# A change to a kernel

A Trainium2 kernel in Tile for eight cores. Each change is traced through the code before it is run; then its result is given, and at the end why.

## The inputs

From the reference program:

~~~python
kernel_name = 'mk_decoder_postln_d1_seqx_r8_4365b9'
~~~

The reference program's inputs, by name, type and shape, before any split over the cores:

~~~text
x: bfloat16 [8, 128, 128]
ctx_1024: bfloat16 [8, 77, 128]
L0_attn_w_qkv: bfloat16 [128, 3072]
L0_attn_w_conv: bfloat16 [16, 1, 13, 1]
L0_attn_w_fc: bfloat16 [1024, 128]
L0_attn_b_fc: bfloat16 [128]
L0_ffn_gate_w: bfloat16 [128, 8]
L0_ffn_w1: bfloat16 [8, 128, 512]
L0_ffn_b1: bfloat16 [8, 512]
L0_ffn_w2: bfloat16 [8, 512, 128]
L0_ffn_b2: bfloat16 [8, 128]
~~~

## The kernel

This version passes the check below.

~~~python
from concourse import mybir
import concourse.bass as bass
from concourse.libnrt import PhysicalAddress
from concourse.replica_groups import get_dma_mask_from_physical, logical_to_physical_core_id
F32 = mybir.dt.float32
F32R = mybir.dt.float32r
BF = mybir.dt.bfloat16
U32 = mybir.dt.uint32
ALU = mybir.AluOpType
ACTF = mybir.ActivationFunctionType
AX = mybir.AxisListType
PSUM = bass.MemoryType.PSUM
ET = mybir.EngineType
def input_shard_spec():
    ax = ("core_a", "core_b", "hbm")
    return {"x": (ax, None, None), "ctx_1024": (ax, None, None)}
def kernel(tc, ins, outs):
    nc = tc.nc
    with tc.tile_pool(name="sb", bufs=1) as sb, tc.tile_pool(name="pv", bufs=1, space=PSUM) as pvp, tc.tile_pool(
        name="ps", bufs=1, space=PSUM
    ) as psp:
        with tc.manual_schedule(engines={ET.PE, ET.DVE, ET.Activation, ET.Pool, ET.SP}):
            body(tc, nc, ins, outs, sb, pvp, psp)
def body(tc, nc, ins, outs, sb, pvp, psp):
    x = ins["x"].rearrange("o t d -> (o t) d")
    ctx = ins["ctx_1024"].rearrange("o t d -> (o t) d")
    wqkv = ins["L0_attn_w_qkv"]
    wconv = ins["L0_attn_w_conv"].rearrange("h a k b -> h (a k b)")
    wfc = ins["L0_attn_w_fc"]
    bfc = ins["L0_attn_b_fc"]
    gate = ins["L0_ffn_gate_w"]
    w1 = ins["L0_ffn_w1"]
    b1 = ins["L0_ffn_b1"]
    w2 = ins["L0_ffn_w2"]
    b2 = ins["L0_ffn_b2"]
    out = outs[0]
    V, S, G, T, Y = nc.vector, nc.scalar, nc.gpsimd, nc.tensor, nc.sync
    def st(shape, dt, name):
        return sb.tile(shape, dt, name=name)
    def ps(shape, name, slot):
        return psp.tile(shape, F32, name=name, tag=slot)
    def q32(k):
        return slice(32 * k, 32 * k + 32)
    def bc4(t):
        return t[:].rearrange("p (o j) -> p o j", o=1).to_broadcast([128, 4, 32])
    def free(later, earlier):
        tc.declare_no_dep(later.ins, earlier.ins, reason="both only read PSUM")
    def row3(ap):
        return ap.rearrange("p (n o) -> p n o", o=1)
    def last_bc(ap, n, k):
        return ap.rearrange("p (n o) -> p n o", o=1).to_broadcast([128, n, k])
    x_sb = st([128, 128], BF, "x_sb")
    Y.dma_start(out=x_sb[:], in_=x[:, :])
    wq = st([128, 1024], BF, "wq")
    S.dma_start(out=wq[:], in_=wqkv[:, 0:1024])
    wc_sb = st([16, 13], BF, "wc_sb")
    Y.dma_start(out=wc_sb[:], in_=wconv[:, :])
    wk = st([128, 1024], BF, "wk")
    Y.dma_start(out=wk[:], in_=wqkv[:, 1024:2048])
    wv = st([128, 1024], BF, "wv")
    Y.dma_start(out=wv[:], in_=wqkv[:, 2048:3072])
    wfc_sb = st([128, 8, 128], BF, "wfc_sb")
    Y.dma_start(out=wfc_sb[:], in_=wfc.rearrange("(c p) o -> p c o", p=128))
    ctx_sb = st([77, 128], BF, "ctx_sb")
    Y.dma_start(out=ctx_sb[:], in_=ctx[:, :])
    bfc_sb = st([1, 128], BF, "bfc_sb")
    Y.dma_start(out=bfc_sb[:], in_=bfc.rearrange("(o d) -> o d", o=1))
    gate_sb = st([128, 8], BF, "gate_sb")
    Y.dma_start(out=gate_sb[:], in_=gate[:, :])
    b1_sb = st([4, 8, 128], BF, "b1_sb")
    Y.dma_start(out=b1_sb[:], in_=b1.rearrange("e (c f) -> c e f", c=4))
    b1r = st([32, 128], BF, "b1r")
    Y.dma_start(out=b1r[:], in_=b1.rearrange("e (c f) -> (e c) f", c=4))
    b2_sb = st([1, 8, 128], BF, "b2_sb")
    Y.dma_start(out=b2_sb[:], in_=b2.rearrange("(o e) d -> o e d", o=1))
    eye3 = st([128, 288], BF, "eye3")
    klBD = st([128, 8, 2, 32], F32, "klBD")
    qlBD = st([128, 8, 128], F32R, "qlBD")
    uBD = st([128, 8, 128], F32R, "uBD")
    onesf = st([1, 128], F32, "onesf")
    V.memset(onesf[:], 1.0)
    wtile = st([128, 512], BF, "wtile")
    V.memset(wtile[:], 0.0)
    nwarm = [0]
    def warm(slot, *cols):
        nwarm[0] += 1
        p = ps([128, 512], f"warm{nwarm[0]}", slot)
        for n in cols:
            T.matmul(p[:, 0:n], lhsT=wtile[:, 0:128], rhs=wtile[:, 0:n], start=True, stop=True)
    V.memset(klBD[:], 0.0)
    V.memset(qlBD[:].bitcast(F32), 0.0)
    G.memset(eye3[:], 0.0)
    G.affine_select(out=eye3[:, 0:128], in_=eye3[:, 0:128], compare_op=ALU.not_equal, fill=1.0, base=0,
                    pattern=[[-1, 128]], channel_multiplier=1)
    G.affine_select(out=eye3[:, 160:288], in_=eye3[:, 160:288], compare_op=ALU.not_equal, fill=1.0, base=-127,
                    pattern=[[1, 128]], channel_multiplier=1)
    V.reduce_max(out=eye3[:, 128:160], in_=eye3[:, 0:128].rearrange("p (m l) -> p m l", l=4), axis=AX.X)
    idf = st([128, 128], F32, "idf")
    V.tensor_copy(idf[:], eye3[:, 0:128])
    iq = st([128, 32], F32, "iq")
    V.reduce_sum(out=iq[:], in_=idf[:].rearrange("p (a b) -> p b a", a=4), axis=AX.X)
    iq35 = st([128, 32], F32, "iq35")
    V.tensor_scalar(iq35[:], iq[:], -3.5, None, ALU.mult)
    iq6 = st([128, 32], F32, "iq6")
    V.tensor_scalar(iq6[:], iq[:], 0.6875, None, ALU.mult)
    i35, i6875 = bc4(iq35), bc4(iq6)
    bones = st([128, 4, 32], F32, "bones")
    qsum = st([128, 4], F32, "qsum")
    V.reduce_sum(out=qsum[:], in_=idf[:].rearrange("p (a b) -> p a b", a=4), axis=AX.X)
    aTI = st([128, 4, 64], F32, "aTI")
    V.tensor_copy(aTI[:, :, 32:64], bc4(iq))
    G.tensor_copy(bones[:], last_bc(qsum[:], 4, 32))
    mhalf = st([128, 1], F32, "mhalf")
    G.memset(mhalf[:], -0.5)
    euler = st([128, 1], F32, "euler")
    G.memset(euler[:], 2.718281828459045)
    idr = st([128, 128], F32R, "idr")
    G.tensor_copy(idr[:], eye3[:, 0:128])
    wpad = st([16, 256], F32, "wpad")
    G.memset(wpad[:], 0.0)
    G.tensor_copy(wpad[:, 121:134], wc_sb[:, ::-1])
    G.tensor_scalar(wpad[:, 127:128], wpad[:, 127:128], 1.0, None, ALU.add)
    wpad_d = nc.dram_tensor("wpad_d", [16, 256], F32)
    Y.dma_start(out=wpad_d[:, :], in_=wpad[:])
    tmat = st([128, 16, 128], F32, "tmat")
    G.memset(uBD[:].bitcast(F32), 0.0)
    cproj = st([128, 128], BF, "cproj")
    ctxP = st([128, 128], BF, "ctxP")
    ctxTr = st([128, 128], F32R, "ctxTr")
    ctxc = st([128, 128], F32R, "ctxc")
    G.tensor_scalar(cproj[:], idf[:], -1.0 / 128, None, ALU.add)
    G.memset(ctxP[:], 0.0)
    G.memset(ctxTr[:].bitcast(F32), 0.0)
    G.memset(ctxc[:].bitcast(F32), 0.0)
    def banks(n, name, bank):
        return pvp.tile([128, n, 512], F32, name=name, tag=name, offset=2048 * bank)
    sim2 = banks(1, "sim2", 0)
    warm("s3", 512, 512, 512, 512)
    xt_ps = ps([128, 288], "xt_ps", "s0")
    T.matmul(xt_ps[:], lhsT=x_sb[:], rhs=eye3[:], start=True, stop=True)
    warm("s3", 512, 512)
    xlhi = st([128, 32], BF, "xlhi")
    V.tensor_copy(xlhi[:], xt_ps[:, 128:160])
    xllo = st([128, 32], BF, "xllo")
    V.tensor_tensor(xllo[:], xt_ps[:, 128:160], xlhi[:], op=ALU.subtract)
    xt = st([128, 128], BF, "xt")
    S.copy(xt[:], xt_ps[:, 0:128])
    xtr = st([128, 128], BF, "xtr")
    S.copy(xtr[:], xt_ps[:, 160:288])
    kl_ps = ps([128, 8, 32], "kl_ps", "s1")
    ql_ps = ps([128, 8, 32], "ql_ps", "s2")
    for p, w in ((ql_ps, wq), (kl_ps, wk)):
        for c in range(8):
            T.matmul(p[:, c, :], lhsT=w[:, c * 128 : (c + 1) * 128], rhs=xlhi[:], start=True, stop=False)
            T.matmul(p[:, c, :], lhsT=w[:, c * 128 : (c + 1) * 128], rhs=xllo[:], start=False, stop=True)
    qlT = st([128, 8, 32], F32, "qlT")
    V.tensor_scalar(qlT[:], ql_ps[:], 1.0 / 32, None, ALU.mult)
    ck0 = S.activation(klBD[0:64, :, 0, :], kl_ps[0:64], ACTF.Copy, scale=0.25)
    ck1 = V.tensor_scalar(klBD[64:128, :, 1, :], kl_ps[64:128], 0.25, None, ALU.mult)
    free(ck1, ck0)
    kT = st([128, 8, 128], F32R, "kT")
    qT = st([128, 8, 128], F32R, "qT")
    v_sb = st([128, 1024], F32R, "v_sb")
    def proj_mm(name, w, rhs, hf, slot):
        p = ps([128, 4, 128], f"{name}{hf}", slot)
        for c in range(4):
            T.matmul(p[:, c, :], lhsT=w[:, (hf * 4 + c) * 128 : (hf * 4 + c + 1) * 128], rhs=rhs, start=True, stop=True)
        return p
    def v_mm(hf, slot):
        p = ps([128, 512], f"v{hf}", slot)
        T.matmul(p[:], lhsT=xt[:], rhs=wv[:, hf * 512 : hf * 512 + 512], start=True, stop=True)
        return p
    k0 = proj_mm("kT", wk, xt[:], 0, "s3")
    for c in range(8):
        T.matmul(sim2[q32(c % 4), 0, (c // 4) * 64 : (c // 4) * 64 + 64], lhsT=qlT[:, c, :],
                 rhs=klBD[:, c].rearrange("p e j -> p (e j)"), start=True, stop=True)
    s2 = sim2[:, 0, 0:128].rearrange("p (g j) -> p g j", j=32)
    mx2 = st([128, 4], F32, "mx2")
    V.tensor_reduce(mx2[:], s2, axis=AX.X, op=ALU.max)
    a_A = st([128, 4, 32], F32, "a_A")
    V.tensor_tensor(a_A[:], s2, last_bc(mx2[:], 4, 32), op=ALU.subtract)
    k1 = proj_mm("kT", wk, xt[:], 1, "s0")
    for e in range(2):
        dst = qlBD[64 * e : 64 * e + 64].rearrange("p (g b) (t e i) -> p g (b t) e i", b=2, t=2, e=2)[:, :, 0::3, e, :]
        S.activation(dst, ql_ps[64 * e : 64 * e + 64].rearrange("p (g b) i -> p g b i", b=2), ACTF.Copy, scale=1.0 / 32)
    S.copy(kT[:, 0:4, :], k0[:])
    S.activation(a_A[:], a_A[:], ACTF.Exp)
    S.copy(kT[:, 4:8, :], k1[:])
    p3 = ps([128, 4, 128], "sim3", "s2")
    def sim3_mm(lo, hi):
        for g in range(lo, hi):
            for b in range(2):
                T.matmul(p3[:, g, :], lhsT=qlBD[:, 2 * g + b, :], rhs=kT[:, 2 * g + b, :], start=b == 0, stop=b == 1)
    sim3_mm(0, 2)
    qp0 = proj_mm("qT", wq, xtr[:], 0, "s3")
    S.copy(qT[:, 0:4, :], qp0[:])
    kl8 = st([128, 8, 64], F32R, "kl8")
    G.tensor_scalar(kl8[:], klBD[:].rearrange("p c e j -> p c (e j)"), 0.125, None, ALU.mult)
    sm2 = st([128, 4], F32, "sm2")
    V.reduce_sum(out=sm2[:], in_=a_A[:], axis=AX.X)
    V.reciprocal(sm2[:], sm2[:])
    an = st([128, 4, 32], F32, "an")
    V.tensor_tensor(an[:], a_A[:], last_bc(sm2[:], 4, 32), op=ALU.mult)
    sim3_mm(2, 4)
    al_ps = ps([128, 256], "al_ps", "s1")
    for r in range(4):
        T.matmul(al_ps[q32(r), 0:128], lhsT=bones[:, r, :], rhs=an[:].rearrange("p g j -> p (g j)"), start=True, stop=True)
    V.transpose(aTI[:, :, 0:32], an[:])
    mine = st([128, 1], F32, "mine")
    V.reduce_max(out=mine[:], in_=al_ps[:, 0:128], axis=AX.X)
    every = st([1, 32], F32, "every")
    with tc.collective(replica_groups=[list(range(8))], shared_outs=[every[:]], sems=1) as cc:
        (recv,) = cc.sems
        inc = cc.remote_dma_broadcast_einops(every[:], mine[0:128:32, :], remote_sem=recv, repeat="R p f -> S f (R p)")
        cc.wait_inc(recv, inc, acquire=[every[:]])
    w1_sb = st([128, 8, 512], BF, "w1_sb")
    w2_sb = st([128, 8, 4, 128], BF, "w2_sb")
    G.tensor_copy(tmat[0:1, :, 0:1], row3(every[:, 0:16]))
    Y.dma_start(out=tmat[:], in_=bass.AP(wpad_d, 0, [[1, 128], [256, 16], [1, 128]]))
    G.tensor_copy(w1_sb[0:1, :, 0:1], row3(every[:, 0:8]))
    G.tensor_copy(w2_sb[0:1, :, 0, 0:1], row3(every[:, 0:8]))
    for hf in range(2):
        e4 = slice(hf * 4, hf * 4 + 4)
        Y.dma_start(out=w1_sb[:, e4, :], in_=w1[e4].rearrange("e d f -> d e f"))
        Y.dma_start(out=w2_sb[:, e4], in_=w2[e4].rearrange("e (c f) o -> f e c o", c=4))
    land = nc.dram_tensor("land", [1024, 128], BF)
    zero = st([128, 1024], BF, "zero")
    G.tensor_copy(zero[0:1, 0:1], every[:, 0:1])
    G.memset(zero[:], 0.0)
    Y.dma_start(out=land[:, :].rearrange("(p a) d -> p (a d)", p=128), in_=zero[:])
    grid = [(r, g) for r in range(4) for g in range(4)]
    ss = banks(4, "ss", 0)
    for r, g in grid:
        T.matmul(ss[q32(g), r, 64:128], lhsT=aTI[q32(r), g, 0:32], rhs=aTI[q32(r), g, :], start=True, stop=True)
    qp1 = proj_mm("qT", wq, xtr[:], 1, "s0")
    S.copy(qT[:, 4:8, :], qp1[:])
    X = st([128, 4, 64], F32, "X0")
    nm3 = st([128, 4], F32, "nm3")
    sm3 = st([128, 4], F32, "sm3")
    a3 = st([128, 4, 128], F32, "a3")
    V.tensor_reduce(nm3[:], p3[:], axis=AX.X, op=ALU.max, negate=True)
    S.copy(X[:, :, 32:64], ss[:, :, 96:128])
    for g in range(4):
        S.activation(a3[:, g, :], p3[:, g, :], ACTF.Exp, bias=nm3[:, g : g + 1], accum_out=sm3[:, g : g + 1])
    T.matmul(al_ps[:, 128:160], lhsT=onesf[:], rhs=every[:], start=True, stop=True)
    p1 = ps([128, 16, 32], "sim1", "s3")
    def sim1_mm(lo, hi):
        for c in range(lo, hi):
            T.matmul(p1[:, 2 * c : 2 * c + 2, :].rearrange("p e j -> p (e j)"), lhsT=qT[:, c, :], rhs=kl8[:, c, :],
                     start=True, stop=True)
    vp0 = v_mm(0, "s0")
    sim1_mm(0, 4)
    al = st([128, 2], F32, "al")
    V.reduce_max(out=al[:, 0:1], in_=al_ps[:, 128:160], axis=AX.X)
    V.reciprocal(al[:, 1:2], al[:, 0:1])
    al = al[:, 1:2]
    Gm = st([128, 4, 32], F32, "G0")
    V.scalar_tensor_tensor(Gm[:], ss[:, :, 64:96], al, i35, op0=ALU.mult, op1=ALU.add)
    V.tensor_scalar(X[:, :, 0:32], ss[:, :, 64:96], al, None, ALU.mult)
    S.copy(v_sb[:, 0:512], vp0[:])
    mx1 = st([128, 16], F32, "mx1")
    a1 = st([128, 16, 32], F32, "a1")
    a3r = st([128, 4, 128], F32R, "a3r")
    a3t = st([128, 4, 128], F32R, "a3t")
    sm1 = st([128, 16], F32, "sm1")
    a1n = st([128, 16, 32], F32, "a1n")
    A = st([128, 4, 128], F32R, "A")
    wfs = st([128, 8], F32, "wfs")
    wff = st([128, 8, 128], F32R, "wff")
    f_B = st([128, 4, 128], F32, "f_B")
    hold = {}
    def a3t_mm(lo, hi):
        if lo == 0:
            hold["a3t"] = ps([128, 4, 128], "a3t_ps", "s2")
        for g in range(lo, hi):
            T.matmul(hold["a3t"][:, g, :], lhsT=a3r[:, g, :], rhs=idr[:], start=True, stop=True)
    def u_mm(lo, hi):
        if lo == 0:
            hold["u"] = ps([128, 8, 64], "u_ps", "s1")
        for c in range(lo, hi):
            T.matmul(hold["u"][:, c, :], lhsT=v_sb[:, c * 128 : (c + 1) * 128],
                     rhs=a3t[:, c // 2, (c % 2) * 64 : (c % 2) * 64 + 64], start=True, stop=True)
    def u_evac(b):
        for e in range(2):
            t = 2 * b + e
            (V.tensor_copy if e else S.copy)(uBD[64 * e : 64 * e + 64, 4 * b : 4 * b + 4, 32 * t : 32 * t + 32],
                                             hold["u"][64 * e : 64 * e + 64, 4 * b : 4 * b + 4, 32 * e : 32 * e + 32])
    def f_mm(lo, hi):
        if lo == 0:
            hold["f"] = ps([128, 4, 128], "pf", "s2")
        for r in range(lo, hi):
            for b in range(2):
                T.matmul(hold["f"][:, r, :], lhsT=uBD[:, r + 4 * b, :], rhs=wff[:, r + 4 * b, :], start=b == 0, stop=b == 1)
    def at_mm(lo, hi):
        if lo == 0:
            hold["at"] = ps([128, 4, 128], "at_ps", "s3")
        for c in range(lo, hi):
            for e in range(2):
                r, g = c % 4, 2 * (c // 4) + e
                T.matmul(hold["at"][q32(r), g, :], lhsT=a1n[:, 2 * c + e, :], rhs=tmat[:, 2 * c + e, :], start=True, stop=True)
    EPSC = (128 * 1e-5) ** 0.5
    c1 = st([128, 129], F32R, "c1")
    c2 = st([128, 129], F32R, "c2")
    onesb = st([1, 128], BF, "onesb")
    ind4 = st([4, 4, 128], BF, "ind4")
    iota8 = st([128, 8], F32, "iota8")
    G.memset(c1[:, 128:129].bitcast(F32), EPSC)
    G.memset(c2[:, 128:129].bitcast(F32), EPSC)
    G.memset(onesb[:], 1.0)
    G.memset(ind4[:], 0.0)
    G.affine_select(out=ind4[:], in_=ind4[:], compare_op=ALU.not_equal, fill=1.0, base=0,
                    pattern=[[-1, 4], [0, 128]], channel_multiplier=1)
    G.iota(iota8[:], pattern=[[1, 8]], base=0, channel_multiplier=0, allow_small_or_imprecise_dtypes=True)
    gatef = st([128, 8], F32, "gatef")
    b1T = st([128, 32], F32, "b1T")
    bs = st([1, 2], F32, "bs")
    bcen = st([1, 128], F32, "bcen")
    def consts(k):
        if k == 0:
            cx_ps = hold["cx"] = ps([128, 512], "cx_ps", "s1")
            T.matmul(cx_ps[:, 0:77], lhsT=ctx_sb[:], rhs=eye3[0:77, 0:77], start=True, stop=True)
            S.copy(ctxP[:, 0:77], cx_ps[:, 0:77])
            V.reduce_sum(out=bs[:, 0:1], in_=bfc_sb[:], axis=AX.X)
            V.tensor_scalar(bs[:, 1:2], bs[:, 0:1], 1.0 / 128, None, ALU.mult)
            G.tensor_scalar(bcen[:], bfc_sb[:], bs[:, 1:2], None, ALU.subtract)
            G.tensor_copy(gatef[:], gate_sb[:])
        elif k == 1:
            cx_ps = hold["cx"]
            T.matmul(cx_ps[0:77, 128:256], lhsT=ctxP[:, 0:77], rhs=cproj[:], start=True, stop=True)
            T.matmul(cx_ps[:, 256:288], lhsT=b1r[:], rhs=eye3[0:32, 0:32], start=True, stop=True)
            S.copy(ctxc[0:77, :], cx_ps[0:77, 128:256])
            S.copy(b1T[:], cx_ps[:, 256:288])
            G.tensor_copy(ctxTr[:, 0:77], ctxP[:, 0:77])
    def c1_init():
        c1_ps = hold["c1"] = ps([128, 128], "c1_ps", "s0")
        T.matmul(c1_ps[:], lhsT=xt[:], rhs=cproj[:], start=True, stop=False)
        T.matmul(c1_ps[:], lhsT=onesf[:], rhs=bcen[:], start=False, stop=False)
    def gapA(it):
        if it == 0:
            sim1_mm(4, 8)
        elif it == 1:
            a3t_mm(0, 4)
        elif it == 2:
            u_mm(0, 3)
        elif it == 3:
            f_mm(0, 1)
        elif it == 4:
            at_mm(0, 2)
        elif it == 5:
            at_mm(6, 8)
            c1_init()
    def gapB(it):
        if it == 0:
            hold["v1"] = v_mm(1, "s0")
            consts(0)
        elif it == 1:
            consts(1)
        elif it == 2:
            u_mm(3, 8)
        elif it == 3:
            f_mm(1, 4)
        elif it == 4:
            at_mm(2, 6)
    def sideS2(it):
        if it == 0:
            V.reciprocal(sm3[:], sm3[:])
            for g in range(4):
                G.tensor_scalar(a3r[:, g, :], a3[:, g, :], sm3[:, g : g + 1], None, ALU.mult)
            V.reduce_max(out=mx1[:], in_=p1[:], axis=AX.X)
        elif it == 1:
            V.tensor_tensor(a1[:], p1[:], last_bc(mx1[:], 16, 32), op=ALU.subtract)
            S.copy(a3t[:], hold["a3t"][:])
        elif it == 2:
            S.activation(a1[:], a1[:], ACTF.Exp)
            S.preload_act_table(ACTF.Gelu_apprx_tanh)
            V.reduce_sum(out=wfs[:, 4:8], in_=wfc_sb[:, 4:8, :], axis=AX.X)
            V.tensor_scalar(wfs[:], wfs[:], 1.0 / 128, None, ALU.mult)
            G.tensor_tensor(wff[:], wfc_sb[:], last_bc(wfs[:], 8, 128), op=ALU.subtract)
        elif it == 3:
            V.reduce_sum(out=sm1[:], in_=a1[:], axis=AX.X)
            V.reciprocal(sm1[:], sm1[:])
            G.tensor_tensor(a1n[:], a1[:], last_bc(sm1[:], 16, 32), op=ALU.mult)
        elif it == 4:
            S.activation(f_B[:], hold["f"][:], ACTF.Copy, scale=al)
    def sideS1(it):
        if it == 1:
            S.copy(v_sb[:, 512:1024], hold["v1"][:])
            V.reduce_sum(out=wfs[:, 0:4], in_=wfc_sb[:, 0:4, :], axis=AX.X)
        elif it == 3:
            u_evac(0)
            u_evac(1)
    for it in range(6):
        last = it == 5
        D = st([128, 4, 32], F32, f"D{it % 2}")
        Tn = st([128, 4, 64], F32, f"Tn{it % 2}")
        Xn = st([128, 4, 64], F32, f"X{(it + 1) % 2}")
        Gn = st([128, 4, 32], F32, f"G{(it + 1) % 2}")
        Gh = st([128, 4, 32], F32, f"Gh{it % 2}")
        lo = 32 if last else 0
        s1 = [banks(2, f"s1a{it}", 0), banks(2, f"s1b{it}", 2)]
        for g, r in grid:
            T.matmul(s1[g // 2][q32(r), g % 2, 0:64], lhsT=Gm[q32(g), r, :], rhs=X[q32(g), r, :], start=True, stop=True)
        if not last:
            V.scalar_tensor_tensor(Gh[:], X[:, :, 0:32], 0.84375, i35, op0=ALU.mult, op1=ALU.add)
        sideS1(it)
        gapA(it)
        def d_evac(k):
            V.scalar_tensor_tensor(D[:, 2 * k : 2 * k + 2], s1[k][:, :, 0:32], 0.25, i6875[:, 0:2], op0=ALU.mult, op1=ALU.add)
        d_evac(0)
        d_evac(1)
        S.copy(Tn[:, 0:2, lo:64], s1[0][:, :, lo:64])
        V.tensor_copy(Tn[:, 2:4, lo:64], s1[1][:, :, lo:64])
        s2 = banks(4, f"s2_{it}", 0)
        for g in range(4):
            for r in range(4):
                T.matmul(s2[q32(g), r, 128 + lo : 192], lhsT=D[q32(r), g, :], rhs=Tn[q32(r), g, lo:64], start=True, stop=True)
        sideS2(it)
        gapB(it)
        if not last:
            V.tensor_tensor(Gn[:], Gh[:], s2[:, :, 128:160], op=ALU.subtract)
        V.scalar_tensor_tensor(Xn[:, :, lo:64], X[:, :, lo:64], 0.84375, s2[:, :, 128 + lo : 192], op0=ALU.mult,
                               op1=ALU.subtract)
        X, Gm = Xn, Gn
    XP = X
    S.copy(A[:], hold["at"][:])
    zf_ps = [banks(2, "zfa", 0), banks(2, "zfb", 2)]
    for g, r in grid:
        T.matmul(zf_ps[g // 2][q32(r), g % 2, 0:128], lhsT=XP[q32(g), r, 32:64], rhs=f_B[q32(g), r, :], start=True, stop=True)
    ZF = st([128, 4, 128], F32R, "ZF")
    V.tensor_copy(ZF[:, 0:2, :], zf_ps[0][:, :, 0:128])
    S.copy(ZF[:, 2:4, :], zf_ps[1][:, :, 0:128])
    c1_ps = hold["c1"]
    for g in range(4):
        T.matmul(c1_ps[:], lhsT=A[:, g, :], rhs=ZF[:, g, :], start=False, stop=g == 3)
    yps = [banks(1, f"y{hf}", hf)[:, 0, :].rearrange("p (e d) -> p e d", e=4) for hf in range(2)]
    hps = {}
    def y_bank(hf):
        T.matmul(yps[hf], lhsT=onesb[:], rhs=b2_sb[:, hf::2, :], start=True, stop=True)
    def h_bank(e, ap, bias):
        hps[e] = ap.rearrange("p (c t) -> p c t", c=4)
        if bias:
            T.matmul(hps[e], lhsT=b1_sb[:, e, :], rhs=ind4[:], start=True, stop=False)
    junk = st([128, 129], F32, "junk")
    ms = st([128, 1], F32, "ms")
    V.tensor_copy(c1[:, 0:128], c1_ps[:])
    S.activation(junk[:], c1[:].bitcast(F32), ACTF.Square, scale=128 ** -0.5, accum_out=ms[:])
    rs1 = st([128, 1], F32, "rs1")
    G.tensor_tensor(rs1[:], ms[:], mhalf[:], op=ALU.pow)
    y_bank(0)
    c1t_ps = ps([128, 128], "c1t_ps", "s1")
    T.matmul(c1t_ps[:], lhsT=c1[:, 0:128], rhs=idr[:], start=True, stop=True)
    y_bank(1)
    c1T = st([128, 128], F32R, "c1T")
    V.tensor_copy(c1T[:], c1t_ps[:])
    h_ps = ps([128, 128], "h_ps", "s3")
    T.matmul(h_ps[:], lhsT=c1T[:], rhs=ctxTr[:], start=True, stop=True)
    h_bank(0, banks(1, "hp0", 2)[:, 0, :], True)
    h_sb = st([128, 128], F32R, "h_sb")
    V.tensor_copy(h_sb[:], h_ps[:])
    dg1 = st([128, 128], F32R, "dg1")
    V.tensor_scalar(dg1[:], idf[:], rs1[:], None, ALU.mult)
    hT_ps = ps([128, 128], "hT_ps", "s3")
    T.matmul(hT_ps[:], lhsT=h_sb[:], rhs=dg1[:], start=True, stop=True)
    ga = st([128, 128], F32R, "ga")
    S.activation(ga[:], hT_ps[:], ACTF.Gelu_apprx_tanh)
    r2_ps = ps([128, 128], "r2_ps", "s2")
    r2t_ps = ps([128, 128], "r2t_ps", "s0")
    T.matmul(r2_ps[:], lhsT=dg1[:], rhs=c1[:, 0:128], start=True, stop=False)
    T.matmul(r2t_ps[:], lhsT=c1[:, 0:128], rhs=dg1[:], start=True, stop=False)
    h_bank(1, banks(1, "hp1", 3)[:, 0, :], True)
    T.matmul(r2_ps[:], lhsT=ga[:], rhs=ctxc[:], start=False, stop=True)
    T.matmul(r2t_ps[:], lhsT=ctxc[:], rhs=ga[:], start=False, stop=True)
    def ln_stats(src, tag):
        bst = st([128, 6], F32, "bst" + tag)
        V.bn_stats(out=bst[:], in_=src)
        bag = st([128, 2], F32, "bag" + tag)
        V.bn_aggr(out=bag[:], in_=bst[:])
        V.tensor_scalar(bag[:, 1:2], bag[:, 1:2], 1e-5, None, ALU.add)
        rs = st([128, 1], F32, "rs" + tag)
        G.tensor_tensor(rs[:], bag[:, 1:2], mhalf[:], op=ALU.pow)
        return bag, rs
    ms2 = st([128, 1], F32, "ms2")
    V.tensor_copy(c2[:, 0:128], r2_ps[:])
    S.activation(junk[:], c2[:].bitcast(F32), ACTF.Square, scale=128 ** -0.5, accum_out=ms2[:])
    S.preload_act_table(ACTF.Gelu)
    rs2 = st([128, 1], F32, "rs2")
    G.tensor_tensor(rs2[:], ms2[:], mhalf[:], op=ALU.pow)
    c2T = st([128, 128], F32, "c2T")
    V.tensor_copy(c2T[:], r2t_ps[:])
    dg2 = st([128, 128], F32R, "dg2")
    V.tensor_scalar(dg2[:], idf[:], rs2[:], None, ALU.mult)
    x2t_ps = ps([128, 128], "x2t_ps", "s3")
    h_bank(2, ps([128, 512], "hp2", "s1")[:], True)
    T.matmul(x2t_ps[:], lhsT=c2[:, 0:128], rhs=dg2[:], start=True, stop=True)
    x2T = st([128, 128], BF, "x2T")
    V.tensor_copy(x2T[:], x2t_ps[:])
    lg_ps = ps([128, 8], "lg_ps", "s2")
    T.matmul(lg_ps[:], lhsT=c2T[:], rhs=gatef[:], start=True, stop=True)
    x2 = st([128, 128], F32, "x2")
    V.tensor_scalar(x2[:], c2[:, 0:128].bitcast(F32), rs2[:], None, ALU.mult)
    lg = st([128, 8], F32, "lg")
    V.tensor_copy(lg[:], lg_ps[:])
    mx8 = st([128, 8], F32, "mx8")
    ix8 = st([128, 8], U32, "ix8")
    V.max(out=mx8[:], in_=lg[:])
    ld = st([128, 8], F32, "ld")
    V.tensor_scalar(ld[:], lg[:], mx8[:, 0:1], rs2[:], ALU.subtract, ALU.mult)
    ee = st([128, 8], F32, "ee")
    G.tensor_tensor(ee[:], euler[:].to_broadcast([128, 8]), ld[:], op=ALU.pow)
    V.max_index(out=ix8[:], in_max=mx8[:], in_values=lg[:])
    ixf = st([128, 1], F32, "ixf")
    V.tensor_copy(ixf[:], ix8[:, 0:1])
    es = st([128, 1], F32, "es")
    V.reduce_sum(out=es[:], in_=ee[:], axis=AX.X)
    ew = st([128, 1], F32, "ew")
    V.reciprocal(ew[:], es[:])
    gt = st([128, 8], F32, "gt")
    V.tensor_scalar(gt[:], iota8[:], ixf[:], ew[:], ALU.is_equal, ALU.mult)
    he = {}
    def w1_mm(e):
        for c in range(4):
            T.matmul(hps[e][:, c, :], lhsT=w1_sb[:, e, c * 128 : (c + 1) * 128], rhs=x2T[:], start=e >= 3,
                     stop=e >= 3 or c == 3)
        he[e] = sb.tile([128, 4, 128], BF, name=f"he{e}")
        if e < 3:
            S.activation(he[e][:], hps[e], ACTF.Gelu)
        else:
            hb = sb.tile([128, 4, 128], F32, name=f"hb{e}")
            V.tensor_tensor(hb[:], hps[e], last_bc(b1T[:, 4 * e : 4 * e + 4], 4, 128), op=ALU.add)
            S.activation(he[e][:], hb[:], ACTF.Gelu)
    acc = [x2]
    def w2_mm(e):
        y = yps[e % 2][:, e // 2, :]
        for c in range(4):
            T.matmul(y, lhsT=he[e][:, c, :], rhs=w2_sb[:, e, c, :], start=False, stop=c == 3, skip_group_check=True)
        nacc = st([128, 128], F32, f"acc{e}")
        V.scalar_tensor_tensor(nacc[:], y, gt[:, e : e + 1], acc[0][:], op0=ALU.mult, op1=ALU.add)
        acc[0] = nacc
    w1_mm(0)
    w1_mm(1)
    w1_mm(2)
    h_bank(3, ps([128, 512], "hp3", "s0")[:], False)
    w1_mm(3)
    w2_mm(0)
    h_bank(4, ps([128, 512], "hp4", "s3")[:], False)
    w1_mm(4)
    w2_mm(1)
    h_bank(5, ps([128, 512], "hp5", "s2")[:], False)
    w1_mm(5)
    w2_mm(2)
    h_bank(6, banks(1, "hp6", 2)[:, 0, :], False)
    w1_mm(6)
    w2_mm(3)
    h_bank(7, banks(1, "hp7", 3)[:, 0, :], False)
    w1_mm(7)
    for e in range(4, 8):
        w2_mm(e)
    bag3, rs3 = ln_stats(acc[0][:], "3")
    o = st([128, 128], BF, "o")
    V.tensor_scalar(o[:], acc[0][:], bag3[:, 0:1], rs3[:], ALU.subtract, ALU.mult)
    with tc.collective(replica_groups=[list(range(8))], shared_outs=[land[:, :]], sems=1) as cc:
        (recv,) = cc.sems
        for arm in tc.SwitchCoreId([ET.Pool]):
            rank = arm.logical % 8
            base = arm.logical - rank
            phys = [logical_to_physical_core_id(base + q, arm.node_id_4) for q in range(8)]
            pa = PhysicalAddress.from_phys(phys[0], node_id=arm.node_id_4)
            masks = [get_dma_mask_from_physical(phys[q], phys[0]) for q in range(8)]
            cc.remote_dma(land[rank * 128 : rank * 128 + 128, :], o[:], remote_sem=recv, pid=pa.pnc, routing_id=pa.rid,
                          dma_engine_mask=masks[rank])
            if rank == 0:
                cc.wait_inc(recv, sum(m.bit_count() for m in masks), acquire=[land[:, :]])
    Y.dma_start(out=out.rearrange("r p f -> (r p) f"), in_=land[:, :])
~~~

## The check

Each version is built for the chip and then run in the instruction-level simulator with its race detector on. The run must end, and the outputs must be finite and agree with the reference within bounds. A version can fail by a data race, a semaphore race, a deadlock, NaN or inf, wrong values, a read of memory that it has not written, or a refusal by the build. The simulator fills memory that was never written with NaN and refuses most reads of bytes that still belong to an earlier tile. Tile gives a tile its slot at its first write; tiles of one tag take their slots in the order in which the code first writes them, while other ready work may be reordered; a deadlock over slots is found when the kernel is built.

## Change 1, to the kernel above

~~~diff
--- before.py
+++ after.py
@@ -63,8 +63,8 @@
     Y.dma_start(out=wfc_sb[:], in_=wfc.rearrange("(c p) o -> p c o", p=128))
     ctx_sb = st([77, 128], BF, "ctx_sb")
     Y.dma_start(out=ctx_sb[:], in_=ctx[:, :])
-    bfc_sb = st([1, 128], BF, "bfc_sb")
-    Y.dma_start(out=bfc_sb[:], in_=bfc.rearrange("(o d) -> o d", o=1))
+    bfc_sb = st([128, 1], BF, "bfc_sb")
+    Y.dma_start(out=bfc_sb[:], in_=bfc.rearrange("(d o) -> d o", o=1))
     gate_sb = st([128, 8], BF, "gate_sb")
     Y.dma_start(out=gate_sb[:], in_=gate[:, :])
     b1_sb = st([4, 8, 128], BF, "b1_sb")
@@ -77,72 +77,85 @@
     klBD = st([128, 8, 2, 32], F32, "klBD")
     qlBD = st([128, 8, 128], F32R, "qlBD")
     uBD = st([128, 8, 128], F32R, "uBD")
-    onesf = st([1, 128], F32, "onesf")
-    V.memset(onesf[:], 1.0)
     wtile = st([128, 512], BF, "wtile")
     V.memset(wtile[:], 0.0)
-    nwarm = [0]
-    def warm(slot, *cols):
-        nwarm[0] += 1
-        p = ps([128, 512], f"warm{nwarm[0]}", slot)
+    def fill(p, *cols):
         for n in cols:
             T.matmul(p[:, 0:n], lhsT=wtile[:, 0:128], rhs=wtile[:, 0:n], start=True, stop=True)
-    V.memset(klBD[:], 0.0)
-    V.memset(qlBD[:].bitcast(F32), 0.0)
+    def warm(name, slot, *cols):
+        fill(ps([128, 512], name, slot), *cols)
     G.memset(eye3[:], 0.0)
     G.affine_select(out=eye3[:, 0:128], in_=eye3[:, 0:128], compare_op=ALU.not_equal, fill=1.0, base=0,
                     pattern=[[-1, 128]], channel_multiplier=1)
     G.affine_select(out=eye3[:, 160:288], in_=eye3[:, 160:288], compare_op=ALU.not_equal, fill=1.0, base=-127,
                     pattern=[[1, 128]], channel_multiplier=1)
+    V.memset(klBD[:], 0.0)
     V.reduce_max(out=eye3[:, 128:160], in_=eye3[:, 0:128].rearrange("p (m l) -> p m l", l=4), axis=AX.X)
+    V.memset(qlBD[:].bitcast(F32), 0.0)
     idf = st([128, 128], F32, "idf")
     V.tensor_copy(idf[:], eye3[:, 0:128])
     iq = st([128, 32], F32, "iq")
-    V.reduce_sum(out=iq[:], in_=idf[:].rearrange("p (a b) -> p b a", a=4), axis=AX.X)
     iq35 = st([128, 32], F32, "iq35")
-    V.tensor_scalar(iq35[:], iq[:], -3.5, None, ALU.mult)
     iq6 = st([128, 32], F32, "iq6")
-    V.tensor_scalar(iq6[:], iq[:], 0.6875, None, ALU.mult)
     i35, i6875 = bc4(iq35), bc4(iq6)
     bones = st([128, 4, 32], F32, "bones")
     qsum = st([128, 4], F32, "qsum")
-    V.reduce_sum(out=qsum[:], in_=idf[:].rearrange("p (a b) -> p a b", a=4), axis=AX.X)
     aTI = st([128, 4, 64], F32, "aTI")
-    V.tensor_copy(aTI[:, :, 32:64], bc4(iq))
-    G.tensor_copy(bones[:], last_bc(qsum[:], 4, 32))
+    onesf = st([1, 128], F32, "onesf")
+    def small_consts():
+        V.reduce_sum(out=qsum[:], in_=idf[:].rearrange("p (a b) -> p a b", a=4), axis=AX.X)
+        V.reduce_sum(out=iq[:], in_=idf[:].rearrange("p (a b) -> p b a", a=4), axis=AX.X)
+        V.tensor_scalar(iq35[:], iq[:], -3.5, None, ALU.mult)
+        V.tensor_scalar(iq6[:], iq[:], 0.6875, None, ALU.mult)
+        V.tensor_copy(aTI[:, :, 32:64], bc4(iq))
+        V.memset(onesf[:], 1.0)
+    G.memset(uBD[:].bitcast(F32), 0.0)
+    zero = st([128, 1024], BF, "zero")
+    G.memset(zero[:], 0.0)
     mhalf = st([128, 1], F32, "mhalf")
     G.memset(mhalf[:], -0.5)
     euler = st([128, 1], F32, "euler")
     G.memset(euler[:], 2.718281828459045)
+    onesb = st([1, 128], BF, "onesb")
+    G.memset(onesb[:], 1.0)
+    wpad = st([16, 256], F32, "wpad")
+    G.memset(wpad[:], 0.0)
     idr = st([128, 128], F32R, "idr")
     G.tensor_copy(idr[:], eye3[:, 0:128])
-    wpad = st([16, 256], F32, "wpad")
-    G.memset(wpad[:], 0.0)
-    G.tensor_copy(wpad[:, 121:134], wc_sb[:, ::-1])
-    G.tensor_scalar(wpad[:, 127:128], wpad[:, 127:128], 1.0, None, ALU.add)
     wpad_d = nc.dram_tensor("wpad_d", [16, 256], F32)
-    Y.dma_start(out=wpad_d[:, :], in_=wpad[:])
     tmat = st([128, 16, 128], F32, "tmat")
-    G.memset(uBD[:].bitcast(F32), 0.0)
     cproj = st([128, 128], BF, "cproj")
     ctxP = st([128, 128], BF, "ctxP")
     ctxTr = st([128, 128], F32R, "ctxTr")
     ctxc = st([128, 128], F32R, "ctxc")
-    G.tensor_scalar(cproj[:], idf[:], -1.0 / 128, None, ALU.add)
-    G.memset(ctxP[:], 0.0)
-    G.memset(ctxTr[:].bitcast(F32), 0.0)
-    G.memset(ctxc[:].bitcast(F32), 0.0)
+    ind4 = st([4, 4, 128], BF, "ind4")
+    EPSC = (128 * 1e-5) ** 0.5
+    c1 = st([128, 129], F32R, "c1")
+    bfcb = st([128, 128], BF, "bfcb")
+    def pool_consts():
+        G.tensor_copy(wpad[:, 121:134], wc_sb[:, ::-1])
+        G.tensor_scalar(wpad[:, 127:128], wpad[:, 127:128], 1.0, None, ALU.add)
+        Y.dma_start(out=wpad_d[:, :], in_=wpad[:])
+        G.tensor_copy(bones[:], last_bc(qsum[:], 4, 32))
+        G.tensor_scalar(cproj[:], idf[:], -1.0 / 128, None, ALU.add)
+        G.memset(ctxP[:], 0.0)
+        G.memset(ctxTr[:].bitcast(F32), 0.0)
+        G.memset(ctxc[:].bitcast(F32), 0.0)
+        G.memset(c1[:, 128:129].bitcast(F32), EPSC)
+        G.tensor_copy(bfcb[:], bfc_sb[:].to_broadcast([128, 128]))
     def banks(n, name, bank):
         return pvp.tile([128, n, 512], F32, name=name, tag=name, offset=2048 * bank)
     sim2 = banks(1, "sim2", 0)
-    warm("s3", 512, 512, 512, 512)
+    warm("warm0", "s3", 512, 512, 512, 512)
     xt_ps = ps([128, 288], "xt_ps", "s0")
     T.matmul(xt_ps[:], lhsT=x_sb[:], rhs=eye3[:], start=True, stop=True)
-    warm("s3", 512, 512)
+    warm("warm1", "s3", 512, 512)
     xlhi = st([128, 32], BF, "xlhi")
     V.tensor_copy(xlhi[:], xt_ps[:, 128:160])
     xllo = st([128, 32], BF, "xllo")
     V.tensor_tensor(xllo[:], xt_ps[:, 128:160], xlhi[:], op=ALU.subtract)
+    small_consts()
+    pool_consts()
     xt = st([128, 128], BF, "xt")
     S.copy(xt[:], xt_ps[:, 0:128])
     xtr = st([128, 128], BF, "xtr")
@@ -176,15 +189,15 @@
                  rhs=klBD[:, c].rearrange("p e j -> p (e j)"), start=True, stop=True)
     s2 = sim2[:, 0, 0:128].rearrange("p (g j) -> p g j", j=32)
     mx2 = st([128, 4], F32, "mx2")
-    V.tensor_reduce(mx2[:], s2, axis=AX.X, op=ALU.max)
+    V.tensor_reduce(mx2[:], s2, axis=AX.X, op=ALU.max, negate=True)
     a_A = st([128, 4, 32], F32, "a_A")
-    V.tensor_tensor(a_A[:], s2, last_bc(mx2[:], 4, 32), op=ALU.subtract)
     k1 = proj_mm("kT", wk, xt[:], 1, "s0")
     for e in range(2):
         dst = qlBD[64 * e : 64 * e + 64].rearrange("p (g b) (t e i) -> p g (b t) e i", b=2, t=2, e=2)[:, :, 0::3, e, :]
         S.activation(dst, ql_ps[64 * e : 64 * e + 64].rearrange("p (g b) i -> p g b i", b=2), ACTF.Copy, scale=1.0 / 32)
     S.copy(kT[:, 0:4, :], k0[:])
-    S.activation(a_A[:], a_A[:], ACTF.Exp)
+    for g in range(4):
+        S.activation(a_A[:, g, :], s2[:, g, :], ACTF.Exp, bias=mx2[:, g : g + 1])
     S.copy(kT[:, 4:8, :], k1[:])
     p3 = ps([128, 4, 128], "sim3", "s2")
     def sim3_mm(lo, hi):
@@ -213,6 +226,36 @@
         (recv,) = cc.sems
         inc = cc.remote_dma_broadcast_einops(every[:], mine[0:128:32, :], remote_sem=recv, repeat="R p f -> S f (R p)")
         cc.wait_inc(recv, inc, acquire=[every[:]])
+    grid = [(r, g) for r in range(4) for g in range(4)]
+    ss = banks(4, "ss", 0)
+    for r, g in grid:
+        T.matmul(ss[q32(g), r, 64:128], lhsT=aTI[q32(r), g, 0:32], rhs=aTI[q32(r), g, :], start=True, stop=True)
+    qp1 = proj_mm("qT", wq, xtr[:], 1, "s0")
+    X = st([128, 4, 64], F32, "X0")
+    S.copy(X[:], ss[:, :, 64:128])
+    S.copy(qT[:, 4:8, :], qp1[:])
+    ba_ps = ps([128, 4, 32], "ba_ps", "s3")
+    for g, r in grid:
+        T.matmul(ba_ps[q32(r), g, :], lhsT=aTI[q32(r), g, 0:32], rhs=aTI[q32(r), g, 0:32], start=True, stop=True)
+    r0 = [banks(2, "r0a", 0), banks(2, "r0b", 2)]
+    for g, r in grid:
+        T.matmul(r0[g // 2][q32(r), g % 2, 0:64], lhsT=X[q32(g), r, 0:32], rhs=X[q32(g), r, :], start=True, stop=True)
+    nm3 = st([128, 4], F32, "nm3")
+    sm3 = st([128, 4], F32, "sm3")
+    a3 = st([128, 4, 128], F32, "a3")
+    V.tensor_reduce(nm3[:], p3[:], axis=AX.X, op=ALU.max, negate=True)
+    XA = st([128, 4, 64], F32, "XA")
+    V.tensor_scalar(XA[:, :, 32:64], an[:], -3.5, None, ALU.mult)
+    V.tensor_scalar(XA[:, :, 0:32], ba_ps[:], -3.5, None, ALU.mult)
+    c2 = st([128, 129], F32R, "c2")
+    iota8 = st([128, 8], F32, "iota8")
+    gatef = st([128, 8], F32, "gatef")
+    G.memset(c2[:, 128:129].bitcast(F32), EPSC)
+    G.memset(ind4[:], 0.0)
+    G.affine_select(out=ind4[:], in_=ind4[:], compare_op=ALU.not_equal, fill=1.0, base=0,
+                    pattern=[[-1, 4], [0, 128]], channel_multiplier=1)
+    G.iota(iota8[:], pattern=[[1, 8]], base=0, channel_multiplier=0, allow_small_or_imprecise_dtypes=True)
+    G.tensor_copy(gatef[:], gate_sb[:])
     w1_sb = st([128, 8, 512], BF, "w1_sb")
     w2_sb = st([128, 8, 4, 128], BF, "w2_sb")
     G.tensor_copy(tmat[0:1, :, 0:1], row3(every[:, 0:16]))
@@ -224,22 +267,8 @@
         Y.dma_start(out=w1_sb[:, e4, :], in_=w1[e4].rearrange("e d f -> d e f"))
         Y.dma_start(out=w2_sb[:, e4], in_=w2[e4].rearrange("e (c f) o -> f e c o", c=4))
     land = nc.dram_tensor("land", [1024, 128], BF)
-    zero = st([128, 1024], BF, "zero")
-    G.tensor_copy(zero[0:1, 0:1], every[:, 0:1])
-    G.memset(zero[:], 0.0)
+    G.tensor_tensor(zero[0:1, 0:1], zero[0:1, 0:1], every[:, 0:1], op=ALU.mult)
     Y.dma_start(out=land[:, :].rearrange("(p a) d -> p (a d)", p=128), in_=zero[:])
-    grid = [(r, g) for r in range(4) for g in range(4)]
-    ss = banks(4, "ss", 0)
-    for r, g in grid:
-        T.matmul(ss[q32(g), r, 64:128], lhsT=aTI[q32(r), g, 0:32], rhs=aTI[q32(r), g, :], start=True, stop=True)
-    qp1 = proj_mm("qT", wq, xtr[:], 1, "s0")
-    S.copy(qT[:, 4:8, :], qp1[:])
-    X = st([128, 4, 64], F32, "X0")
-    nm3 = st([128, 4], F32, "nm3")
-    sm3 = st([128, 4], F32, "sm3")
-    a3 = st([128, 4, 128], F32, "a3")
-    V.tensor_reduce(nm3[:], p3[:], axis=AX.X, op=ALU.max, negate=True)
-    S.copy(X[:, :, 32:64], ss[:, :, 96:128])
     for g in range(4):
         S.activation(a3[:, g, :], p3[:, g, :], ACTF.Exp, bias=nm3[:, g : g + 1], accum_out=sm3[:, g : g + 1])
     T.matmul(al_ps[:, 128:160], lhsT=onesf[:], rhs=every[:], start=True, stop=True)
@@ -248,15 +277,13 @@
         for c in range(lo, hi):
             T.matmul(p1[:, 2 * c : 2 * c + 2, :].rearrange("p e j -> p (e j)"), lhsT=qT[:, c, :], rhs=kl8[:, c, :],
                      start=True, stop=True)
+    sim1_mm(0, 4)
     vp0 = v_mm(0, "s0")
-    sim1_mm(0, 4)
-    al = st([128, 2], F32, "al")
-    V.reduce_max(out=al[:, 0:1], in_=al_ps[:, 128:160], axis=AX.X)
-    V.reciprocal(al[:, 1:2], al[:, 0:1])
-    al = al[:, 1:2]
-    Gm = st([128, 4, 32], F32, "G0")
-    V.scalar_tensor_tensor(Gm[:], ss[:, :, 64:96], al, i35, op0=ALU.mult, op1=ALU.add)
-    V.tensor_scalar(X[:, :, 0:32], ss[:, :, 64:96], al, None, ALU.mult)
+    sc = st([128, 5], F32, "sc")
+    al, aq, na, a84 = (sc[:, k : k + 1] for k in range(1, 5))
+    V.reduce_max(out=sc[:, 0:1], in_=al_ps[:, 128:160], axis=AX.X)
+    V.reciprocal(al, sc[:, 0:1])
+    V.tensor_scalar(aq, al, 0.25, None, ALU.mult)
     S.copy(v_sb[:, 0:512], vp0[:])
     mx1 = st([128, 16], F32, "mx1")
     a1 = st([128, 16, 32], F32, "a1")
@@ -266,6 +293,7 @@
     a1n = st([128, 16, 32], F32, "a1n")
     A = st([128, 4, 128], F32R, "A")
     wfs = st([128, 8], F32, "wfs")
+    wtr = st([128, 8, 64], F32, "wtr")
     wff = st([128, 8, 128], F32R, "wff")
     f_B = st([128, 4, 128], F32, "f_B")
     hold = {}
@@ -298,32 +326,12 @@
             for e in range(2):
                 r, g = c % 4, 2 * (c // 4) + e
                 T.matmul(hold["at"][q32(r), g, :], lhsT=a1n[:, 2 * c + e, :], rhs=tmat[:, 2 * c + e, :], start=True, stop=True)
-    EPSC = (128 * 1e-5) ** 0.5
-    c1 = st([128, 129], F32R, "c1")
-    c2 = st([128, 129], F32R, "c2")
-    onesb = st([1, 128], BF, "onesb")
-    ind4 = st([4, 4, 128], BF, "ind4")
-    iota8 = st([128, 8], F32, "iota8")
-    G.memset(c1[:, 128:129].bitcast(F32), EPSC)
-    G.memset(c2[:, 128:129].bitcast(F32), EPSC)
-    G.memset(onesb[:], 1.0)
-    G.memset(ind4[:], 0.0)
-    G.affine_select(out=ind4[:], in_=ind4[:], compare_op=ALU.not_equal, fill=1.0, base=0,
-                    pattern=[[-1, 4], [0, 128]], channel_multiplier=1)
-    G.iota(iota8[:], pattern=[[1, 8]], base=0, channel_multiplier=0, allow_small_or_imprecise_dtypes=True)
-    gatef = st([128, 8], F32, "gatef")
     b1T = st([128, 32], F32, "b1T")
-    bs = st([1, 2], F32, "bs")
-    bcen = st([1, 128], F32, "bcen")
     def consts(k):
         if k == 0:
             cx_ps = hold["cx"] = ps([128, 512], "cx_ps", "s1")
             T.matmul(cx_ps[:, 0:77], lhsT=ctx_sb[:], rhs=eye3[0:77, 0:77], start=True, stop=True)
             S.copy(ctxP[:, 0:77], cx_ps[:, 0:77])
-            V.reduce_sum(out=bs[:, 0:1], in_=bfc_sb[:], axis=AX.X)
-            V.tensor_scalar(bs[:, 1:2], bs[:, 0:1], 1.0 / 128, None, ALU.mult)
-            G.tensor_scalar(bcen[:], bfc_sb[:], bs[:, 1:2], None, ALU.subtract)
-            G.tensor_copy(gatef[:], gate_sb[:])
         elif k == 1:
             cx_ps = hold["cx"]
             T.matmul(cx_ps[0:77, 128:256], lhsT=ctxP[:, 0:77], rhs=cproj[:], start=True, stop=True)
@@ -331,64 +339,72 @@
             S.copy(ctxc[0:77, :], cx_ps[0:77, 128:256])
             S.copy(b1T[:], cx_ps[:, 256:288])
             G.tensor_copy(ctxTr[:, 0:77], ctxP[:, 0:77])
+            G.tensor_tensor(wtr[:], wfc_sb[:, :, 0:64], wfc_sb[:, :, 64:128], op=ALU.add)
+            n = 32
+            while n > 1:
+                G.tensor_tensor(wtr[:, :, 0:n], wtr[:, :, 0:n], wtr[:, :, n : 2 * n], op=ALU.add)
+                n //= 2
+            G.tensor_tensor(row3(wfs[:]), wtr[:, :, 0:1], wtr[:, :, 1:2], op=ALU.add)
+            G.tensor_scalar(wfs[:], wfs[:], 1.0 / 128, None, ALU.mult)
     def c1_init():
         c1_ps = hold["c1"] = ps([128, 128], "c1_ps", "s0")
         T.matmul(c1_ps[:], lhsT=xt[:], rhs=cproj[:], start=True, stop=False)
-        T.matmul(c1_ps[:], lhsT=onesf[:], rhs=bcen[:], start=False, stop=False)
+        T.matmul(c1_ps[:], lhsT=bfcb[:], rhs=cproj[:], start=False, stop=False)
     def gapA(it):
+        if it == 1:
+            consts(1)
+        elif it == 2:
+            c1_init()
+            u_mm(0, 2)
+        elif it == 3:
+            at_mm(0, 3)
+        elif it == 4:
+            at_mm(6, 8)
+            f_mm(0, 1)
+        elif it == 5:
+            f_mm(3, 4)
+    def gapB(it):
         if it == 0:
             sim1_mm(4, 8)
+            hold["v1"] = v_mm(1, "s0")
+            consts(0)
         elif it == 1:
             a3t_mm(0, 4)
         elif it == 2:
-            u_mm(0, 3)
+            u_mm(2, 8)
         elif it == 3:
-            f_mm(0, 1)
+            at_mm(3, 6)
         elif it == 4:
-            at_mm(0, 2)
-        elif it == 5:
-            at_mm(6, 8)
-            c1_init()
-    def gapB(it):
-        if it == 0:
-            hold["v1"] = v_mm(1, "s0")
-            consts(0)
-        elif it == 1:
-            consts(1)
-        elif it == 2:
-            u_mm(3, 8)
-        elif it == 3:
-            f_mm(1, 4)
-        elif it == 4:
-            at_mm(2, 6)
+            f_mm(1, 3)
     def sideS2(it):
         if it == 0:
             V.reciprocal(sm3[:], sm3[:])
             for g in range(4):
                 G.tensor_scalar(a3r[:, g, :], a3[:, g, :], sm3[:, g : g + 1], None, ALU.mult)
             V.reduce_max(out=mx1[:], in_=p1[:], axis=AX.X)
+            V.tensor_scalar(na, al, -1.0, None, ALU.mult)
+            V.tensor_scalar(a84, al, 0.84375, None, ALU.mult)
         elif it == 1:
             V.tensor_tensor(a1[:], p1[:], last_bc(mx1[:], 16, 32), op=ALU.subtract)
+            S.activation(a1[:], a1[:], ACTF.Exp)
+        elif it == 2:
             S.copy(a3t[:], hold["a3t"][:])
-        elif it == 2:
-            S.activation(a1[:], a1[:], ACTF.Exp)
-            S.preload_act_table(ACTF.Gelu_apprx_tanh)
-            V.reduce_sum(out=wfs[:, 4:8], in_=wfc_sb[:, 4:8, :], axis=AX.X)
-            V.tensor_scalar(wfs[:], wfs[:], 1.0 / 128, None, ALU.mult)
-            G.tensor_tensor(wff[:], wfc_sb[:], last_bc(wfs[:], 8, 128), op=ALU.subtract)
-        elif it == 3:
             V.reduce_sum(out=sm1[:], in_=a1[:], axis=AX.X)
             V.reciprocal(sm1[:], sm1[:])
             G.tensor_tensor(a1n[:], a1[:], last_bc(sm1[:], 16, 32), op=ALU.mult)
+            G.tensor_tensor(wff[:], wfc_sb[:], last_bc(wfs[:], 8, 128), op=ALU.subtract)
+            S.preload_act_table(ACTF.Gelu_apprx_tanh)
+        elif it == 3:
+            u_evac(0)
+            u_evac(1)
         elif it == 4:
+            pass
+        elif it == 5:
             S.activation(f_B[:], hold["f"][:], ACTF.Copy, scale=al)
     def sideS1(it):
         if it == 1:
             S.copy(v_sb[:, 512:1024], hold["v1"][:])
-            V.reduce_sum(out=wfs[:, 0:4], in_=wfc_sb[:, 0:4, :], axis=AX.X)
-        elif it == 3:
-            u_evac(0)
-            u_evac(1)
+    Gm = None
     for it in range(6):
         last = it == 5
         D = st([128, 4, 32], F32, f"D{it % 2}")
@@ -397,27 +413,36 @@
         Gn = st([128, 4, 32], F32, f"G{(it + 1) % 2}")
         Gh = st([128, 4, 32], F32, f"Gh{it % 2}")
         lo = 32 if last else 0
-        s1 = [banks(2, f"s1a{it}", 0), banks(2, f"s1b{it}", 2)]
-        for g, r in grid:
-            T.matmul(s1[g // 2][q32(r), g % 2, 0:64], lhsT=Gm[q32(g), r, :], rhs=X[q32(g), r, :], start=True, stop=True)
-        if not last:
-            V.scalar_tensor_tensor(Gh[:], X[:, :, 0:32], 0.84375, i35, op0=ALU.mult, op1=ALU.add)
-        sideS1(it)
-        gapA(it)
-        def d_evac(k):
-            V.scalar_tensor_tensor(D[:, 2 * k : 2 * k + 2], s1[k][:, :, 0:32], 0.25, i6875[:, 0:2], op0=ALU.mult, op1=ALU.add)
-        d_evac(0)
-        d_evac(1)
-        S.copy(Tn[:, 0:2, lo:64], s1[0][:, :, lo:64])
-        V.tensor_copy(Tn[:, 2:4, lo:64], s1[1][:, :, lo:64])
+        if it == 0:
+            for k in range(2):
+                V.scalar_tensor_tensor(Tn[:, 2 * k : 2 * k + 2], r0[k][:, :, 0:64], al, XA[:, 2 * k : 2 * k + 2],
+                                       op0=ALU.mult, op1=ALU.add)
+            for k in range(2):
+                V.scalar_tensor_tensor(D[:, 2 * k : 2 * k + 2], Tn[:, 2 * k : 2 * k + 2, 0:32], aq, i6875[:, 0:2],
+                                       op0=ALU.mult, op1=ALU.add)
+        else:
+            s1 = [banks(2, f"s1a{it}", 0), banks(2, f"s1b{it}", 2)]
+            for g, r in grid:
+                T.matmul(s1[g // 2][q32(r), g % 2, 0:64], lhsT=Gm[q32(g), r, :], rhs=X[q32(g), r, :], start=True, stop=True)
+            if not last:
+                V.scalar_tensor_tensor(Gh[:], X[:, :, 0:32], a84, i35, op0=ALU.mult, op1=ALU.add)
+            sideS1(it)
+            gapA(it)
+            for k in range(2):
+                V.scalar_tensor_tensor(D[:, 2 * k : 2 * k + 2], s1[k][:, :, 0:32], aq, i6875[:, 0:2], op0=ALU.mult,
+                                       op1=ALU.add)
+            S.copy(Tn[:, 0:2, lo:64], s1[0][:, :, lo:64])
+            V.tensor_copy(Tn[:, 2:4, lo:64], s1[1][:, :, lo:64])
         s2 = banks(4, f"s2_{it}", 0)
         for g in range(4):
             for r in range(4):
                 T.matmul(s2[q32(g), r, 128 + lo : 192], lhsT=D[q32(r), g, :], rhs=Tn[q32(r), g, lo:64], start=True, stop=True)
         sideS2(it)
         gapB(it)
+        if it == 0:
+            V.scalar_tensor_tensor(Gh[:], X[:, :, 0:32], a84, i35, op0=ALU.mult, op1=ALU.add)
         if not last:
-            V.tensor_tensor(Gn[:], Gh[:], s2[:, :, 128:160], op=ALU.subtract)
+            V.scalar_tensor_tensor(Gn[:], s2[:, :, 128:160], na, Gh[:], op0=ALU.mult, op1=ALU.add)
         V.scalar_tensor_tensor(Xn[:, :, lo:64], X[:, :, lo:64], 0.84375, s2[:, :, 128 + lo : 192], op0=ALU.mult,
                                op1=ALU.subtract)
         X, Gm = Xn, Gn
~~~

### Trace

1. Hunks in order.
 - `bfc_sb` becomes `[128, 1]`, loaded by a transposed view of `bfc`.
 - `onesf`, the warm helper, the memsets and the small constants are reordered into `small_consts()` and `pool_consts()`; `bfcb` `[128,128]` is new, `c1[:, 128:129]` and `ind4` move, `zero` is cleared early.
 - `mx2` is negated and used as the Exp bias straight from `sim2` (bank 0).
 - `ss`, `qp1` (s0), `X`, new `ba_ps` (s3), new `r0a`/`r0b` (banks 0-3), `XA`, `c2`, `iota8` and `gatef` follow the broadcast.
 - `zero[0:1, 0:1]` is multiplied by `every`.
 - `sc` replaces `al`; the initial `Gm` goes; `wtr` is new.
 - `consts`, `c1_init`, `gapA`, `gapB`, `sideS2` and `sideS1` get new schedules.
 - Iteration 0 skips the s1 matmuls, `sideS1` and `gapA`; the updates use `aq`, `na`, `a84`.

2. Early constants. `bfc_sb` is written by its DMA before `G.tensor_copy(bfcb[:], bfc_sb[:].to_broadcast([128, 128]))`. `cproj` is written one call earlier and reads `idf`, which `V.tensor_copy(idf[:], ...)` has written. `qsum` is written in `small_consts()`, called before `pool_consts()`. `i35` and `i6875` are only views of `iq35` and `iq6`; their first read lies in the loop. As lhsT, `bfcb[k, m] = bfc[k]`, so each output row is `bfc` times `cproj`, the centred bias that `bcen` held. This closes.

3. Softmax without the subtraction. `mx2` holds minus the maximum, and `S.activation(a_A[:, g, :], s2[:, g, :], ACTF.Exp, bias=mx2[:, g : g + 1])` gives exp(s - max). All of `a_A` is written over four trips before `reduce_sum`. Bank 0 is next taken by `ss`, whose matmuls need `aTI`, which depends on that Exp. No problem.

4. The new first step. `S.copy(X[:], ss[:, :, 64:128])` supplies both halves of `X`: the product and, through the identity in `aTI[..., 32:64]`, the transposed block. `r0` has banks 0-3 and its operands are `X`, so `ss` has been read first. `ba_ps` takes s3 after `qp0`, which `S.copy(qT[:, 0:4, :], qp0[:])` reads earlier. `XA` is filled in both halves, from `an` and `ba_ps`. With `Tn = al*r0 - 3.5*[..]` and `D = aq*Tn + 0.6875 I`, the factor `al` left out of `X` comes back through `aq`, `na` and `a84`, and finally through `scale=al` on `f_B`. Consistent on algebra.

5. Slot s3 continued: `ba_ps` covers 128 of 512 columns, and `p1 = ps([128, 16, 32], "sim1", "s3")` covers all 512. `sim1_mm(0, 4)` writes `p1[:, 0:8, :]`, that is columns 0-255. Who writes columns 256-511, and before which read?

6. Loop, trip it = 0. The `if it == 0` branch does only the `Tn` and `D` operations; `gapA(0)` is not called. Then come the s2 matmuls, then `sideS2(it)`, then `gapB(it)`. `sideS2(0)` still has `V.reduce_max(out=mx1[:], in_=p1[:], axis=AX.X)`, reading all 16 groups. `sim1_mm(4, 8)` now stands in `gapB(0)`, after that call. Formerly it stood in `gapA(0)`, ahead of it.

7. Could something order the late matmuls first? Dependencies follow code order, so the later write waits on the earlier read, not the reverse. The schedule is manual on all five engines, so neither is moved. Columns 256-511 of that bank were last written by `qp0` (`[128, 4, 128]`), an earlier tile of tag s3. The reduce therefore reads bytes that `p1` has never written. Mathematically the softmax does not depend on the value subtracted, so a stale finite maximum might cancel; but the check refuses the read itself.

8. Trip it = 1. `sideS1(1)` copies `v1`, made in `gapB(0)`. `consts(1)` reads `cx_ps` from `gapB(0)`. `wtr` halves from 64 to 2 columns (n = 32, 16, 8, 4, 2), then the last add goes into `wfs`; all parts are written before being read. `sideS2(1)` makes `a1` from `p1` and `mx1`. `gapB(1)` runs `a3t_mm(0, 4)` in s2, after the four Exp reads of `p3`. Fine apart from the inherited `mx1`.

9. Trip it = 2. `gapA(2)` runs `c1_init()` then `u_mm(0, 2)`, whose matmuls take `rhs=a3t[:, c // 2, (c % 2) * 64 : (c % 2) * 64 + 64]`, so `a3t[:, 0, :]`. Who has written `a3t`? Its only writer is `S.copy(a3t[:], hold["a3t"][:])`, now in `sideS2(2)`, which runs after `gapA(2)` in the same trip. So this too is a read before the first write, of a tile that has no data at all. In the former code the copy was in `sideS2(1)`, one trip earlier. Here the values matter: they feed `u_ps` directly.

10. Trip it = 3. `at_mm(0, 3)` needs `a1n` from `sideS2(2)` and `tmat`; s3 is free since `a1` was made. `u_evac` in `sideS2(3)` follows `u_mm(2, 8)` from `gapB(2)`. `at_mm(3, 6)` follows in `gapB(3)`. Good.

11. Trips 4 and 5. `f_mm(0, 1)` needs `uBD` from trip 3 and `wff` from trip 2; s2 was released by the `a3t` copy. `f_mm(1, 3)` and `f_mm(3, 4)` complete it, and `f_B` is made in `sideS2(5)`. `c1_ps` keeps s0 from trip 2 to the final accumulation; the next s0 tile is `r2t_ps`, after `c1` is copied. No slot cycle appears.

12. Weighing. Two reads precede their writers in code order on every schedule: `p1[:, 8:16, :]` by the reduction in trip 0, and `a3t` by `u_mm(0, 2)` in trip 2. Whether a tile with no earlier write is already refused while the program is built is not shown, but either way the fault is a read of memory never written. No race or deadlock was found, and the finite-value question comes later than the refused read. The forecast is a failure by reading unwritten or foreign bytes, met first at `V.reduce_max(out=mx1[:], in_=p1[:], axis=AX.X)`.

Verdict before the run: it reads memory that it has not written, or goes out of bounds (chance of passing: 3 in 100).

### Result

The version read memory that it had not written, or went out of bounds.

~~~text
concourse.bass_interp.WorkerFailure: Worker process crashed during simulation: 1 (exit code 1), 2 (exit code 1), 3 (exit code 1), 4 (exit code 1), 5 (exit code 1), 6 (exit code 1), 7 (exit code 1), 8 (exit code 1)
Worker 1 raised RuntimeError: Attempt to read data for psum tensor sim1_410 (id: 17) accessed memory that's potentially conflicting with
- qT0_285 (line 41, id: 10)
(The other workers' errors are in this exception's `raised`, and on stderr.)
~~~

## Trying a fix

Steps 5 to 7 found it: `sim1_410` (id 17) is `p1`; `qT0_285` (line 41, id 10) is `qp0`, still owner of columns 256-511. Step 9 names the same slip for `a3t`. The reduction moves to `sideS2(1)`, the copy to `sideS1(2)`; both matmul schedules stay.

~~~diff
--- before.py
+++ after.py
@@ -382,12 +382,11 @@
             for g in range(4):
                 G.tensor_scalar(a3r[:, g, :], a3[:, g, :], sm3[:, g : g + 1], None, ALU.mult)
-            V.reduce_max(out=mx1[:], in_=p1[:], axis=AX.X)
             V.tensor_scalar(na, al, -1.0, None, ALU.mult)
             V.tensor_scalar(a84, al, 0.84375, None, ALU.mult)
         elif it == 1:
+            V.reduce_max(out=mx1[:], in_=p1[:], axis=AX.X)
             V.tensor_tensor(a1[:], p1[:], last_bc(mx1[:], 16, 32), op=ALU.subtract)
             S.activation(a1[:], a1[:], ACTF.Exp)
         elif it == 2:
-            S.copy(a3t[:], hold["a3t"][:])
             V.reduce_sum(out=sm1[:], in_=a1[:], axis=AX.X)
             V.reciprocal(sm1[:], sm1[:])
@@ -405,4 +404,6 @@
         if it == 1:
             S.copy(v_sb[:, 512:1024], hold["v1"][:])
+        elif it == 2:
+            S.copy(a3t[:], hold["a3t"][:])
     Gm = None
     for it in range(6):
~~~

All eight `sim1_mm` products precede the reduction, and `a3t_mm(0, 4)` precedes the copy, which precedes `u_mm(0, 2)`. No tile, byte or slot order is added: `at_ps` takes s3 and `pf` takes s2 only after these reads. The scaling by `al` works out in the first step as well. What remains is a fault later in the run that the early stop hid, such as the centred bias through `bfcb` or a numerical bound; neither shows in the code. Chance of passing: 88 in 100.

The patched version passed the check.

The pass confirms the two moves together; neither was tested alone, and the patched version was not run on a chip. The patch cures both reads and keeps the new matmul hooks. It gives up the place of the `mx1` reduction beside the trip 0 `s2` matmuls, and in trip 2 `S.copy(a3t[:], hold["a3t"][:])` now stands ahead of the `Tn` copy on the same engine.

## Why change 1 failed

The deciding rule is the check's: most reads of bytes that still belong to an earlier tile are refused, and this reduction is one of them. A newer tile of the same slot hands over only the bytes that it has written. In the starting kernel `gapA(0)` ran `sim1_mm(4, 8)` ahead of `sideS2(0)`. For `a3t` the rule is that this read of memory never written fails the check; there the copy in `sideS2(1)` came a trip before `u_mm(0, 3)`.

On a chip the reported read would yield a wrong `mx1`; a softmax cancels a finite shift unless Exp overflows or the sum vanishes, so harm from it is unclear. By the code the unwritten `a3t` would feed wrong values into `u_ps`.

The trace in hindsight. The forecast was right, and the cause too: steps 5 to 7 decided it, and step 7 even named `qp0`. Step 1 puts too much into `small_consts()` and `pool_consts()`: the warm helper and the memsets of `klBD`, `qlBD` and `uBD`, among others, stay outside both. Step 2's "written one call earlier" is false: in `pool_consts()` the `cproj` call stands five calls before the `bfcb` copy. Step 4's "finally through `scale=al` on `f_B`" is loose: that scale already stood in the starting kernel and serves the half of `X` used by `XP`, which was never scaled by `al`; the factor that this change leaves out of `X[:, :, 0:32]` returns through `al` in the first `Tn` and through `aq`, `na` and `a84`. Step 12's doubt about a refusal at the build is settled: the error came during simulation, so the build had let both reads through. Step 9's `a3t` fault was not reached in the failing run, and the patched version lacks it, so no run shows it alone.

To carry over. When matmuls that fill part of a PSUM tile are moved to a later hook, check that every column is written before the first reduction over the whole tile, following the order in which the loop calls its hooks. Do the same for an evacuating copy and its first reader.
